# A change to a kernel

A Trainium2 kernel in raw Bass. Each change is traced through the code before it is run; then its result is given, and at the end why.

## The inputs

From the reference program:

~~~python
kernel_name = 'mk_flamingo_gated_d2_seqx_r8_8f09aa'
~~~

The reference program's inputs, by name, type and shape:

~~~text
x: float32 [1, 1024, 128]
ctx_768: float32 [1, 6404, 96]
mask_BxS_bf1: bool [1, 1024]
mask_BxS2_bf1: bool [1, 6404]
g_xattn: float32 [2]
g_ffn: float32 [2]
L0_xattn_Wq: float32 [128, 128]
L0_xattn_Wk: float32 [96, 128]
L0_xattn_Wv: float32 [96, 128]
L0_xattn_W_film_in: float32 [128, 256]
L0_xattn_b_film_in: float32 [256]
L0_xattn_W_film_out: float32 [128, 256]
L0_xattn_b_film_out: float32 [256]
L0_xattn_g_norm_in: float32 [128]
L0_xattn_b_norm_in: float32 [128]
L0_xattn_g_norm_out: float32 [128]
L0_xattn_b_norm_out: float32 [128]
L0_xattn_g_ffn: float32 [128]
L0_xattn_b_ffn: float32 [128]
L0_xattn_W1: float32 [128, 512]
L0_xattn_b1: float32 [512]
L0_xattn_W2: float32 [512, 128]
L0_xattn_b2: float32 [128]
L0_xattn_log_dt: float32 [128]
L0_xattn_A_re: float32 [128, 64]
L0_xattn_A_im: float32 [128, 64]
L0_xattn_C_re: float32 [128, 64]
L0_xattn_C_im: float32 [128, 64]
L0_xattn_D_skip: float32 [128]
L0_xattn_mod_gate: float32 []
L0_ffn_U1: float32 [128, 32]
L0_ffn_V1: float32 [32, 512]
L0_ffn_b1: float32 [512]
L0_ffn_U2: float32 [512, 32]
L0_ffn_V2: float32 [32, 128]
L0_ffn_b2: float32 [128]
L1_xattn_wq: float32 [128, 128]
L1_xattn_bq: float32 [128]
L1_xattn_wk: float32 [96, 128]
L1_xattn_bk: float32 [128]
L1_xattn_wv: float32 [96, 128]
L1_xattn_bv: float32 [128]
L1_xattn_wo: float32 [128, 128]
L1_xattn_bo: float32 [128]
L1_ffn_gate_w: float32 [128, 8]
L1_ffn_gate_b: float32 [8]
L1_ffn_w1: float32 [8, 128, 512]
L1_ffn_b1: float32 [8, 512]
L1_ffn_w2: float32 [8, 512, 128]
L1_ffn_b2: float32 [8, 128]
L1_ffn_ln_g: float32 [128]
L1_ffn_ln_b: float32 [128]
~~~

## The kernel

This version passes the check below. Parts that the changes do not touch are left out, as marked.

~~~python
import numpy as np
import concourse.bass as bass
from concourse import mybir
from contextlib import ExitStack
F32 = mybir.dt.float32
BF16 = mybir.dt.bfloat16
U8 = mybir.dt.uint8
U32 = mybir.dt.uint32
I32 = mybir.dt.int32
ALU = mybir.AluOpType
ACT = mybir.ActivationFunctionType
AX = mybir.AxisListType
P = 128
T = 1024
NT = T // P
TB = 512
NB = T // TB
D = 128
# ... lines 19 to 21 left out
GP = NG * P
# ... lines 23 to 29 left out
HID = 512
RANK = 32
E = 8
# ... lines 33 to 40 left out
LN_EPS = 1e-5
# ... lines 42 to 65 left out
def program(nc, A, whole):
    stage_sems = {}
    stage = [0]
    def S(name):
        if name not in stage_sems:
            stage_sems[name] = nc.alloc_semaphore(name=f"{name}_{stage[0]}")
        return stage_sems[name]
    def next_stage():
# ... lines 74 to 79 left out
        ln_stats.n = 0
    def sb(ctx, name, shape, dt=F32):
        return ctx.enter_context(nc.sbuf_tensor(name, shape, dt))
    SPARE[:] = [whole.enter_context(nc.semaphore("spare"))]
    V, C, M, PL = nc.vector, nc.scalar, nc.tensor, nc.gpsimd
    dchain = Chain(V, S("dve_chain"))
# ... lines 86 to 88 left out
    ps = whole.enter_context(nc.psum_tensor("ps", [P, 8, 512], F32))
# ... lines 90 to 93 left out
    share_rows = nc.dram_tensor("share_rows", [E, T], F32).ap()
    ns_lines = nc.dram_tensor("ns_lines", [LEVELS, H1 * T], BF16).ap()
    mask_line = nc.dram_tensor("mask_line", [3, GP], BF16).ap()
    ident = sb(whole, "ident", [P, P])
# ... lines 98 to 105 left out
    gt = sb(whole, "gt", [P, 4])
    stats = sb(whole, "stats", [P, NT, 6])
    mv = sb(whole, "mv", [P, NT, 2])
    vare = sb(whole, "vare", [P, NT])
    sdev = sb(whole, "sdev", [P, NT])
    rstd = sb(whole, "rstd", [P, NT])
    c_t = sb(whole, "c_t", [P, NT, D])
    q1_parts = nc.dram_tensor("q1_parts", [LEVELS, P, T], BF16).ap()
    def every_tile(row):
        return row[:, :].unsqueeze(1).to_broadcast([P, NT, D])
    def flat(tile):
        return tile[:, :, :].rearrange("p a b -> p (a b)")
    def ln_stats(src, ready, wait=True):
        for t in range(NT):
            V.bn_stats(stats[:, t, :], src[:, t, :]).then_inc(S("ln_stats"), 1)
        ln_stats.n += NT
        V.wait_ge(S("ln_stats"), ln_stats.n)
        for t in range(NT):
            last = V.bn_aggr(mv[:, t, :], stats[:, t, :])
            last.then_inc(S("ln_stats"), 1)
        ln_stats.n += NT
        V.wait_ge(S("ln_stats"), ln_stats.n)
        V.tensor_scalar(vare[:, :], mv[:, :, 1], LN_EPS, None, ALU.add).then_inc(ready, 1)
    ln_stats.n = 0
    def ln_sqrt(count, ready, done):
        C.wait_ge(ready, count)
        C.activation(sdev[:, :], vare[:, :], ACT.Sqrt).then_inc(done, 1)
    def ln_apply(dst, src, done, count, out_sem):
        V.wait_ge(done, count)
        dchain(V.reciprocal(rstd[:, :], sdev[:, :]))
        for t in range(NT):
            V.tensor_scalar(dst[:, t, :], src[:, t, :], mv[:, t, 0:1], rstd[:, t:t + 1],
                            ALU.subtract, ALU.mult).then_inc(out_sem, 1)
    def transpose_tiles(src, bank, done):
        for t in range(NT):
            last = M.transpose(ps[:, bank + t // 4, (t % 4) * P:(t % 4 + 1) * P], src[:, t, :], ident[:, :])
# ... lines 142 to 147 left out
    with ExitStack() as b1:
        xnT = flat(c_t)
# ... lines 150 to 204 left out
        with nc.Block() as block:
            @block.sync
            def _(sp):
                sp.dma_start(x_first[:, :, :], A["x"][0].rearrange("(n p) d -> p n d", p=P)).then_inc(S("x_in"), 16)
                sp.dma_start(ident[:, :], A["ident"]).then_inc(S("w_in"), 16)
# ... lines 210 to 218 left out
                sp.dma_start(dskip[:, :], A["L0_xattn_D_skip"].unsqueeze(0)).then_inc(S("s4_in"), 16)
# ... lines 220 to 265 left out
            def _(pool):
# ... lines 267 to 288 left out
                for i in range(NGROUP):
                    w, r = width(i), i % 2
                    pool.wait_ge(S("k1_h"), i + 1)
                    pchain(PL.tensor_tensor(res1[:, 0:w], k1f[:, r, 0:w], kl1[:, r, 0, 0:w], ALU.subtract))
                    pchain(PL.tensor_copy(kl1[:, r, 1, 0:w], res1[:, 0:w]))
                    PL.tensor_tensor(kl1[:, r, 2, 0:w], res1[:, 0:w], kl1[:, r, 1, 0:w], ALU.subtract)\
# ... lines 295 to 297 left out
            def _(act):
# ... lines 299 to 316 left out
                ln_sqrt(1, S("ln_var"), S("ln_sd"))
# ... lines 318 to 320 left out
                C.copy(xnT[:, :], ps[:, 0:2, :].rearrange("p a b -> p (a b)")).then_inc(S("xnT_sb"), 1)
# ... lines 322 to 327 left out
                for i in range(NGROUP):
                    w, r = width(i), i % 2
                    for n in ([0] if i == 0 else []) + ([i + 1] if i + 1 < NGROUP else []):
# ... lines 331 to 333 left out
                        C.copy(ctxT[:, n % 2, 0:width(n)], ps[0:DC, 4, 0:width(n)]).then_inc(S("ctxT_sb"), 1)
# ... lines 335 to 343 left out
                    C.copy(kl1[:, r, 0, 0:w], k1f[:, r, 0:w]).then_inc(S("k1_h"), 1)
                    C.copy(K0[:, i * GROUP:i * GROUP + w], ps[:, 5, 0:w]).then_inc(S("k0_evac"), 1)
# ... lines 346 to 348 left out
                    C.copy(V0[:, i % VSLOTS, 0:w // P, :],
# ... lines 350 to 368 left out
            def _(dve):
# ... lines 370 to 372 left out
                over_d = lambda t: t.unsqueeze(1).to_broadcast([P, KTAP, D])
                over_steps = steps[:, :].unsqueeze(2).to_broadcast([P, KTAP, D])
# ... lines 375 to 377 left out
                def phases(dst, scratch):
                    ts(table_(scratch), table_(dst), cos_turn[:, 0:1], ROUND, ALU.add, ALU.add)
                    V.scalar_tensor_tensor(table_(dst), table_(scratch), ROUND, table_(dst), ALU.subtract, ALU.subtract)\
                        .then_inc(S("phase_ready"), 1)
                def s4_rates():
# ... lines 383 to 386 left out
                    ts(a(t2), a(t1), ROUND, ROUND, ALU.add, ALU.subtract)
                    V.tensor_tensor(a(tau), a(t1), a(t2), ALU.subtract).then_inc(S("tau_ready"), 1)
                    dve.wait_ge(S("tau_ready"), 1)
                    for half in (slice(0, NS), slice(NS, 2 * NS)):
                        V.tensor_copy(rows[:, 0, half], a(rr)).then_inc(S("rate_rows"), 1)
                        V.tensor_copy(rows[:, 1, half], a(tau)).then_inc(S("rate_rows"), 1)
# ... lines 393 to 401 left out
                def s4_coefficients():
# ... lines 403 to 410 left out
                    tt(a(nr), a(nr), a(t1), ALU.subtract)
# ... lines 412 to 417 left out
                    dchain(V.reciprocal(a(den), a(den)))
# ... lines 419 to 424 left out
                    tt(a(t2), a(t2), a(z), ALU.subtract)
                    tt(a(t2), a(t2), a(den), ALU.mult)
                    for half, sign in ((slice(0, NS), 2.0), (slice(NS, 2 * NS), -2.0)):
                        ts(rows[:, 2, half], a(t1), sign, None, ALU.mult)
                        ts(rows[:, 3, half], a(t2), sign, None, ALU.mult)
                    V.tensor_copy(dt[:, :], dt[:, :]).then_inc(S("rows_ready"), 1)
                def s4_rate_tables():
# ... lines 432 to 435 left out
                    ts(work[:, 0, :], a(turnsA), ROUND, ROUND, ALU.add, ALU.subtract)
                    tt(a(turnsA), a(turnsA), work[:, 0, :], ALU.subtract)
# ... lines 438 to 469 left out
                ln_stats(x_first, S("ln_var"))
                ln_apply(xn_first, x_first, S("ln_sd"), 1, S("xn_ready"))
# ... lines 472 to 521 left out
            def _(pe):
# ... lines 523 to 526 left out
                for b in range(NB):
                    last = M.matmul(ps[:, 2 + b, :], wq0[:, :], xnT[:, b * TB:(b + 1) * TB], start=True, stop=True)
                last.then_inc(S("q_ps"), 1)
                def turn(i):
# ... lines 531 to 533 left out
                    for c in range(width(i) // P):
                        last = M.transpose(ps[0:DC, 4, c * P:(c + 1) * P], ctx_in[:, i % NR, c, :], ident[:, :])
                    last.then_inc(S("ctxT_ps"), 1)
                turn(0)
                for i in range(NGROUP):
# ... lines 539 to 552 left out
                    for c in range(w // P):
                        for bank, cols in zip(v_banks(i), (slice(0, P), slice(P, 2 * P))):
# ... lines 555 to 557 left out
                    if i == PE_AT["rates"]:
                        pe.wait_ge(S("rate_rows"), 4)
                        for k in range(2):
                            last = M.transpose(ps[:, 3, k * D:(k + 1) * D], rows[:, k, :], ident[:, :])
                        last.then_inc(S("rates_ps"), 1)
                    if i == PE_AT["coefficients"]:
                        pe.wait_ge(S("rates_ready"), 1)
                        pe.wait_ge(S("rows_ready"), 1)
                        for k in range(2, 4):
                            last = M.transpose(ps[:, 3, k * D:(k + 1) * D], rows[:, k, :], ident[:, :])
# ... lines 568 to 584 left out
    NI = H0 * NT
# ... lines 586 to 633 left out
    with ExitStack() as b2:
# ... lines 635 to 647 left out
        hidden = sb(b2, "hidden", [P, NI])
# ... lines 649 to 653 left out
        def chunk(c):
            return slice(CUTS[c], CUTS[c + 1])
# ... lines 656 to 684 left out
        with nc.Block() as block:
            @block.tensor
            def _(pe):
# ... lines 688 to 699 left out
                def turn_group(u, j):
# ... lines 701 to 709 left out
                    for c in range(4 * j, min(4 * j + 4, NG)):
                        w = min(P, G - c * P)
                        last = M.transpose(ps[0:w, turn_bank(m), (c % 4) * P:(c % 4 + 1) * P],
                                           both[:, mean_of(u), c * P:c * P + w], ident[:, :])
# ... lines 714 to 753 left out
            def _(act):
                def evac(n, g):
# ... lines 756 to 761 left out
                    C.copy(srow[:, n % SLOTS, g0:g1],
                           ps[:, b:b + -(-(g1 - g0) // 512), :].rearrange("p a b -> p (a b)")[:, 0:g1 - g0])\
                        .then_inc(S("evac"), 1)
                def exp_shift(n):
                    k = n % SLOTS
                    s = slice(k, k + 1)
# ... lines 768 to 777 left out
                def queries(n):
# ... lines 779 to 781 left out
                    rows_ = slice(DH0 * h, DH0 * (h + 1))
                    C.copy(qst[rows_, h, :], Q0[rows_, t * P:(t + 1) * P]).then_inc(S("q_placed"), 1)
                def mean_copy(u, j):
# ... lines 785 to 790 left out
                    if j == NTURN - 1:
                        full, part = n - P, G - (NG - 1) * P
                        C.copy(meanT[:, slot, 0:full], last[:, 0:full]).then_inc(S("meanT_full"), 1)
                        act.wait_ge(S("meanT_full"), u + 1)
                        done = C.copy(meanT[0:part, slot, full:n], last[0:part, full:n])
                    else:
                        done = C.copy(meanT[:, slot, 0:n], last[:, 0:n])
                    done.then_inc(S("evac") if m < IN_TAIL else S("tail_copied"), 1)
                def sums_copy(u):
                    act.wait_ge(S("summed"), (u + 1) * NTURN)
                    C.copy(c_t[:, u, :], ps[:, 7, 0:D]).then_inc(S("c_read"), 1)
# ... lines 802 to 836 left out
            def _(dve):
# ... lines 838 to 843 left out
                def pick(n, k):
# ... lines 845 to 854 left out
                    elif k % 2:
                        r = k // 2
                        dve.wait_ge(S("picked"), done)
                        if k == 1:
                            V.tensor_scalar(hidden[:, n:n + 1], cand[:, b, FEW - 1:FEW], 0.0, None, ALU.add)\
# ... lines 860 to 899 left out
                dchain(V.tensor_tensor(odd2, hidden[:, :], edges[:, :, 2], ALU.max))
                dchain(V.tensor_tensor(odd, odd2, edges[:, :, 1], ALU.is_gt))
                dchain(V.tensor_tensor(odd2, edges[:, :, 0], edges[:, :, 1], ALU.subtract))
# ... lines 903 to 945 left out
    with nc.If(l0_general > 0):
        with ExitStack() as b3:
            row = sb(b3, "row", [P, GP])
# ... lines 949 to 961 left out
            with nc.Block() as block:
                @block.gpsimd
                def _(pool):
# ... lines 965 to 968 left out
                    for h in range(H0):
                        rows_ = slice(DH0 * h, DH0 * (h + 1))
                        PL.tensor_copy(QZ[rows_, h, :], Q0[rows_, 0:T]).then_inc(S("qz"), 1)
# ... lines 972 to 981 left out
                def _(pe):
# ... lines 983 to 991 left out
                    with pe.Fori(0, H0) as h:
                        with pe.Fori(0, NT) as t:
# ... lines 994 to 997 left out
                            for j in range(NBK):
                                scores(h, i, NBK + j)
                                pe.wait_ge(S("g_kept"), i * NBK + j + 2)
                                for c in range(bank_width(j) // P):
                                    last = M.transpose(ps[:, 2 + j % 2, c * P:(c + 1) * P], pg[:, j % 2, c * P:(c + 1) * P],
                                                       ident[:, :])
# ... lines 1004 to 1013 left out
                def _(act):
                    act.sem_inc(S("g_read"), 2)
                    with act.Fori(0, NI) as i:
                        for j in range(NBK):
# ... lines 1018 to 1021 left out
                            C.copy(row[:, j * 512:j * 512 + w], ps[:, j % 2, 0:w]).then_inc(S("g_read"), 1)
# ... lines 1023 to 1032 left out
                def _(dve):
# ... lines 1034 to 1037 left out
                    with dve.Fori(0, H0) as h:
                        with dve.Fori(0, NT) as t:
# ... lines 1040 to 1044 left out
                            for r in range(TOPK // 8):
                                top = t40[:, 8 * r:8 * r + 8]
                                dchain(V.max(top, row[:, :]), before_max=True)
                                dchain(V.match_replace(row[:, :], top, row[:, :], LOWEST), before_max=True)
                            V.tensor_scalar(nmax[:, :], t40[:, 0:1], -1.0, None, ALU.mult).then_inc(S("g_max"), 1)
                            for j in range(NBK):
                                w = bank_width(j)
                                dve.wait_ge(S("g_read"), i * 2 * NBK + NBK + j + 3)
                                V.scalar_tensor_tensor(pg[:, j % 2, 0:w], row[:, j * 512:j * 512 + w], LOWEST,
# ... lines 1054 to 1060 left out
                            dchain(V.reciprocal(zinv[:, :], zinv[:, :]))
# ... lines 1062 to 1064 left out
                            dchain(V.tensor_tensor(tile, tile, junk2[:, :].unsqueeze(1), ALU.add))
# ... lines 1066 to 1070 left out
    NF = HID // P
    xn = sb(whole, "xn", [P, NT, D])
    w1 = sb(whole, "w1", [P, HID])
    w2 = sb(whole, "w2", [P, NF, D])
    b1c = sb(whole, "b1c", [P, NF])
    row6 = {n: sb(whole, "row6_" + n, [P, D]) for n in ("b2", "g_norm_out", "b_norm_out")}
    assert RANK * NF == P
    u1 = sb(whole, "u1", [P, NF, RANK])
    v1w = sb(whole, "v1w", [P, P])
    b1c7 = sb(whole, "b1c7", [P, NF])
    u2 = sb(whole, "u2", [P, NF, RANK])
# ... lines 1082 to 1085 left out
    x_sb = sb(whole, "x_sb", [P, NT, D])
# ... lines 1087 to 1118 left out
    with ExitStack() as b5:
# ... lines 1120 to 1137 left out
        with nc.Block() as block:
            @block.sync
            def _(sp):
                sp.dma_start(xn[:, :, :], xn_rows).then_inc(S("xn_in"), 16)
# ... lines 1142 to 1148 left out
                sp.dma_start(w1[:, :], A["L0_xattn_W1"]).then_inc(S("w1_in"), 16)
                sp.dma_start(w2[:, :, :], A["L0_xattn_W2"].rearrange("(f p) d -> p f d", p=P)).then_inc(S("ffn_in"), 16)
# ... lines 1151 to 1156 left out
                for f in range(NF):
                    four = slice(RANK * f, RANK * (f + 1))
# ... lines 1159 to 1167 left out
                sp.dma_start(x_sb[:, :, :], A["x"][0].rearrange("(n p) d -> p n d", p=P)).then_inc(S("ffn_in"), 16)
# ... lines 1169 to 1171 left out
                sp.wait_ge(S("ffn_in"), 16 * (6 + 9 + 3 * (NF - 1)))
            @block.tensor
            def _(pe):
# ... lines 1175 to 1177 left out
                for part in range(2):
                    for half in range(2):
                        bank = ps[:, 2 + 2 * part + half, :]
                        if half == 0:
# ... lines 1182 to 1186 left out
                        last = M.matmul(bank, dft[:, FK1 + part, :], taps[:, 4 * half:4 * half + 4, :],
# ... lines 1188 to 1201 left out
                for half in range(2):
                    pe.wait_ge(S("xf_ready"), 4 * half + 4)
                    for part in range(2):
                        last = M.matmul(ps[:, SPECX_BANK[half] + part, :], dft[:, FX + part, :],
                                        xf[:, 4 * half:4 * half + 4, :], start=True, stop=True)
# ... lines 1207 to 1209 left out
                for f in range(NF):
                    last = M.matmul(ps[:, 6, f:f + 1], w1[:, f * P:(f + 1) * P], gbf[:, 1:2], start=True, stop=True)
# ... lines 1212 to 1214 left out
                for n, m in enumerate(reversed(range(NT))):
                    for k, table in enumerate((IFS, IFI, IFN)):
                        pe.wait_ge(S("prod_ready"), 3 * n + k + 1)
                        for half in range(2):
                            lo_, hi_ = max(m, 4 * half), 4 * half + 4
# ... lines 1220 to 1222 left out
                            last = M.matmul(ps[:, half, (lo_ - 4 * half) * D:(hi_ - 4 * half) * D],
                                            dft[:, table, :], prod[:, n % 2, k, lo_ - m:hi_ - m, :],
                                            start=not started[half], stop=end, skip_group_check=True)
                            started[half] = True
                    last.then_inc(S("prod_used"), 1)
            @block.scalar
            def _(act):
# ... lines 1230 to 1233 left out
                C.copy(cT5[:, :], flat(ps[:, 0:2, :])).then_inc(S("cT5_ready"), 1)
                ln_sqrt(1, S("ln_in_var"), S("ln_in_sd"))
# ... lines 1236 to 1243 left out
                for part in range(2):
                    act.wait_ge(S("spec_k_ps"), part + 1)
                    C.copy(spec_k[:, part, :, :].rearrange("p b c -> p (b c)"), flat(ps[:, 2 + 2 * part:4 + 2 * part, :]))\
                        .then_inc(S("spec_k_ready"), 1)
                for half in range(2):
                    act.wait_ge(S("spec_x_ps"), half + 1)
                    C.copy(spec_x[:, :, 4 * half:4 * half + 4, :].rearrange("p a b c -> p a (b c)"),
                           ps[:, SPECX_BANK[half]:SPECX_BANK[half] + 2, :]).then_inc(S("spec_x_ready"), 1)
                act.wait_ge(S("b1_ps"), 1)
                C.activation(w1[:, :], w1[:, :], ACT.Identity, scale=gbf[:, 0:1]).then_inc(S("w1_scaled"), 1)
                ln_sqrt(1, S("ln_f_var"), S("ln_f_sd"))
            @block.gpsimd
            def _(pool):
                pool.wait_ge(S("spec_k_ready"), 2)
                PL.tensor_tensor(dif_k[:, :, :], spec_k[:, 1, :, :], spec_k[:, 0, :, :], ALU.subtract).then_inc(S("k_sums"), 1)
                PL.tensor_tensor(sum_k[:, :, :], spec_k[:, 1, :, :], spec_k[:, 0, :, :], ALU.add).then_inc(S("k_sums"), 1)
            @block.vector
            def _(dve):
# ... lines 1262 to 1265 left out
                ln_stats(xn, S("ln_in_var"))
# ... lines 1267 to 1277 left out
                dchain(V.reciprocal(rstd[:, :], sdev[:, :]))
                for t in range(NT + 2):
# ... lines 1280 to 1283 left out
                    if 1 <= t <= NT:
                        dve.wait_ge(S("film_read"), t)
                        V.scalar_tensor_tensor(xf[:, t - 1, :], xn[:, t - 1, :], mv[:, t - 1, 0:1], film[:, t - 1, 0, :],
                                               ALU.subtract, ALU.mult).then_inc(S("xf_scaled"), 1)
                    if t >= 2:
                        dve.wait_ge(S("xf_scaled"), t - 1)
                        V.scalar_tensor_tensor(xf[:, t - 2, :], xf[:, t - 2, :], rstd[:, t - 2:t - 1], film[:, t - 2, 1, :],
                                               ALU.mult, ALU.add).then_inc(S("xf_ready"), 1)
                dve.wait_ge(S("film_read"), NT)
                dchain(V.tensor_tensor(film[:, :, 3, :], film[:, :, 3, :], w(xn), ALU.add))
                dve.wait_ge(S("k_sums"), 2)
                for r, m in enumerate(reversed(range(NT))):
# ... lines 1296 to 1303 left out
                    for k, (xs, ks) in enumerate(factors):
                        V.tensor_tensor(prod[:, r % 2, k, 0:n, :], xs, ks.unsqueeze(1).to_broadcast([P, n, D]), ALU.mult)\
                            .then_inc(S("prod_ready"), 1)
                dve.wait_ge(S("b1_ps"), 1)
                dchain(V.tensor_tensor(b1c[:, :], b1c[:, :], ps[:, 6, 0:NF], ALU.add))
# ... lines 1309 to 1311 left out
                ln_stats(xt, S("ln_f_var"))
                ln_apply(xf, xt, S("ln_f_sd"), 1, S("xl_ready"))
        with nc.Block() as block:
# ... lines 1315 to 1318 left out
            def _(act):
                act.wait_ge(S("xfT_ps"), 1)
                C.copy(wT[:, :], flat(ps[:, 0:2, :])).then_inc(S("wT_ready"), 1)
# ... lines 1322 to 1324 left out
    def load_query_lines(sp, queries_in):
        for par in range(2):
            r0 = 64 * par + ROW1
            sp.dma_start(Q1v[r0:r0 + LEVELS, :, par, :],
                         mask_line[1, 0:T].unsqueeze(0).unsqueeze(0).to_broadcast([LEVELS, H1 // 2, T])).then_inc(queries_in, 16)
            sp.dma_start(Q1v[r0 + LEVELS:r0 + LEVELS + 1, :, par, :],
                         mask_line[2:3, 0:T].unsqueeze(1).to_broadcast([1, H1 // 2, T])).then_inc(queries_in, 16)
# ... lines 1332 to 1337 left out
    with ExitStack() as b6:
        hid = sb(b6, "hid", [P, NB, NF, TB])
        yo = sb(b6, "yo", [P, NT, D])
        with nc.Block() as block:
            @block.tensor
            def _(pe):
                for tb in range(NB):
                    for f in range(NF):
                        if tb:
                            pe.wait_ge(S("hid6"), (tb - 1) * NF + f + 1)
                        M.matmul(ps[:, f, :], w1[:, f * P:(f + 1) * P], wT[:, tb * TB:(tb + 1) * TB],
                                 start=True, stop=True).then_inc(S("hid6_ps"), 1)
                for t in range(NT):
                    pe.wait_ge(S("hid6"), (t // 4 + 1) * NF)
                    for f in range(NF):
                        last = M.matmul(ps[:, 4 + t // 4, (t % 4) * P:(t % 4 + 1) * P],
                                        hid[:, t // 4, f, (t % 4) * P:(t % 4 + 1) * P], w2[:, f, :],
                                        start=f == 0, stop=f == NF - 1)
                last.then_inc(S("out6_ps"), 1)
                pe.wait_ge(S("xn6"), NT)
                transpose_tiles(xn, 0, S("xn6T_ps"))
            @block.scalar
            def _(act):
                C.activation(gt[:, :], gates[:, :], ACT.Tanh).then_inc(S("gt_ready"), 1)
                for u in range(NB * NF):
                    act.wait_ge(S("hid6_ps"), u + 1)
                    C.activation(hid[:, u // NF, u % NF, :], ps[:, u % NF, :], ACT.Gelu,
                                 bias=b1c[:, u % NF:u % NF + 1]).then_inc(S("hid6"), 1)
                ln_sqrt(1, S("ln_o_var"), S("ln_o_sd"))
                ln_sqrt(1, S("ln_x1_var"), S("ln_x1_sd"))
                act.wait_ge(S("xn6T_ps"), 1)
                C.copy(wT[:, :], flat(ps[:, 0:2, :])).then_inc(S("wT6"), 1)
            @block.vector
            def _(dve):
                w = lambda t: t[:, :, :]
                dchain(V.tensor_tensor(w(xt), w(xt), every_tile(row6["b2"]), ALU.add))
                dve.wait_ge(S("gt_ready"), 1)
                for n in ("g_norm_out", "b_norm_out"):
                    dchain(V.tensor_scalar(row6[n][:, :], row6[n][:, :], gt[:, 0:1], None, ALU.mult))
                dchain(V.tensor_tensor(w(x_sb), w(x_sb), every_tile(row6["b_norm_out"]), ALU.add))
                dve.wait_ge(S("out6_ps"), 1)
                dchain(V.tensor_tensor(w(xt), ps[:, 4:6, :].rearrange("p a (b d) -> p (a b) d", d=D), w(xt), ALU.add))
                ln_stats(xt, S("ln_o_var"))
                ln_apply(yo, xt, S("ln_o_sd"), 1, S("yo_ready"))
                dve.wait_ge(S("yo_ready"), NT)
                dchain(V.tensor_tensor(w(yo), w(yo), every_tile(row6["g_norm_out"]), ALU.mult))
                dchain(V.tensor_tensor(w(x_sb), w(x_sb), w(yo), ALU.add))
                ln_stats(x_sb, S("ln_x1_var"))
                ln_apply(xn, x_sb, S("ln_x1_sd"), 1, S("xn6"))
    with ExitStack() as b7:
        lowT = sb(b7, "lowT", [P, T])
        lowT2 = sb(b7, "lowT2", [P, T])
        hid = sb(b7, "hid7", [P, NB, NF, TB])
# ... lines 1391 to 1399 left out
        with nc.Block() as block:
# ... lines 1401 to 1409 left out
            def _(pe):
                for tb in range(NB):
                    last = M.matmul(ps[:, 6 + tb, :], u1[:, :, :].rearrange("p f r -> p (f r)"), wT[:, tb * TB:(tb + 1) * TB], start=True, stop=True)
                last.then_inc(S("low_ps"), 1)
                pe.wait_ge(S("low_sb"), 1)
                for tb in range(NB):
                    for f in range(NF):
                        if tb:
                            pe.wait_ge(S("hid7"), (tb - 1) * NF + f + 1)
                        four = slice(RANK * f, RANK * (f + 1))
                        M.matmul(ps[:, f, :], v1w[four, :], lowT[four, tb * TB:(tb + 1) * TB],
                                 start=True, stop=True, tile_position=(RANK * f, 0)).then_inc(S("hid7_ps"), 1)
                for tb in range(NB):
                    pe.wait_ge(S("hid7"), (tb + 1) * NF)
                    for f in range(NF):
                        last = M.matmul(ps[RANK * f:RANK * (f + 1), 6 + tb, :], u2[:, f, :], hid[:, tb, f, :],
# ... lines 1426 to 1433 left out
                transpose_tiles(xn, 0, S("xn7T_ps"))
                pe.wait_ge(S("wT7"), 1)
                for tb in range(NB):
                    last = M.matmul(ps[:, 2 + tb, :], wq1[:, :], wT[:, tb * TB:(tb + 1) * TB], start=True, stop=True)
                last.then_inc(S("q1_ps"), 1)
                pe.wait_ge(S("bound_ready"), 1)
                M.matmul(ps[0:1, 6, 0:P], bound[:, :], ident[:, :], start=True, stop=True).then_inc(S("bound_ps"), 1)
                pe.wait_ge(S("qsel_in"), 16)
                for j in range(H1 // 2):
                    four = slice(32 * (j // 2), 32 * (j // 2 + 1))
# ... lines 1444 to 1446 left out
                    for lv in range(LEVELS):
                        pe.wait_ge(S("q1_split"), lv + 1)
                        for tb in range(NB):
                            last = M.matmul(ps[:, 2 * (j % QP) + tb, :], qsel[four, j % 2, lv, :],
                                            ql[four, lv, tb * TB:(tb + 1) * TB], start=lv == 0, stop=lv == LEVELS - 1,
# ... lines 1452 to 1457 left out
            def _(act):
                act.wait_ge(S("low_ps"), 1)
                C.copy(lowT[:, :], flat(ps[:, 6:8, :])).then_inc(S("low_sb"), 1)
                for u in range(NB * NF):
                    act.wait_ge(S("hid7_ps"), u + 1)
                    C.activation(hid[:, u // NF, u % NF, :], ps[:, u % NF, :], ACT.Gelu_apprx_tanh,
                                 bias=b1c7[:, u % NF:u % NF + 1]).then_inc(S("hid7"), 1)
                act.wait_ge(S("low_ps"), 2)
                C.copy(lowT2[:, :], flat(ps[:, 6:8, :])).then_inc(S("low_sb"), 1)
                ln_sqrt(1, S("ln_x2_var"), S("ln_x2_sd"))
                act.wait_ge(S("xn7T_ps"), 1)
                C.copy(wT[:, :], flat(ps[:, 0:2, :])).then_inc(S("wT7"), 1)
                act.wait_ge(S("q1_ps"), 1)
                act.wait_ge(S("bq1s"), 1)
                C.activation(qs[:, :], flat(ps[:, 2:4, :]), ACT.Identity, bias=bq1s[:, 0:1], scale=SC1).then_inc(S("q1_sb"), 1)
                act.wait_ge(S("qline_in"), 16)
                half = slice(0, P // 2)
                for j in range(H1 // 2):
                    act.wait_ge(S("q1_turned"), j + 1)
                    C.activation(Q1[half, 2 * j, :], flat(ps[half, 2 * (j % QP):2 * (j % QP) + 2, :]), ACT.Identity,
                                 bias=qline[half, 0:1]).then_inc(S("q1_low"), 1)
            @block.vector
            def _(dve):
                w = lambda t: t[:, :, :]
                V.tensor_scalar(bq1s[:, :], bq1[:, :], SC1, None, ALU.mult).then_inc(S("bq1s"), 1)
                dchain(V.tensor_scalar(b2r[:, :], b2r[:, :], gt[:, 2:3], None, ALU.mult))
                dchain(V.tensor_tensor(w(x_sb), w(x_sb), every_tile(b2r), ALU.add))
                dve.wait_ge(S("out7_ps"), 1)
                dchain(V.scalar_tensor_tensor(flat(x_sb), ps[:, 4:6, :].rearrange("p a b -> p (a b)"), gt[:, 2:3], flat(x_sb), ALU.mult, ALU.add))
                ln_stats(x_sb, S("ln_x2_var"))
                ln_apply(xn, x_sb, S("ln_x2_sd"), 1, S("xn7"))
# ... lines 1489 to 1494 left out
                dchain(V.tensor_tensor(qs[:, :], qs[:, :], ql[:, 0, :], ALU.subtract))
                V.tensor_copy(ql[:, 1, :], qs[:, :]).then_inc(S("q1_split"), 1)
                dve.wait_ge(S("q1_split"), 2)
                V.tensor_tensor(ql[:, 2, :], qs[:, :], ql[:, 1, :], ALU.subtract).then_inc(S("q1_split"), 1)
                dve.wait_ge(S("qline_in"), 16)
                half = slice(P // 2, P)
                for j in range(H1 // 2):
                    dve.wait_ge(S("q1_turned"), j + 1)
                    V.tensor_scalar(Q1[half, 2 * j + 1, :], flat(ps[half, 2 * (j % QP):2 * (j % QP) + 2, :]),
                                    qline[half, 0:1], None, ALU.add).then_inc(S("q1_high"), 1)
# ... lines 1505 to 1510 left out
    with nc.If(l1_general > 0):
        with ExitStack() as b7g:
# ... lines 1513 to 1521 left out
            with nc.Block() as block:
# ... lines 1523 to 1553 left out
                def _(pe):
                    pe.wait_ge(S("g1_first"), 16 * (16 + 2 * (8 + KIN + VIN)))
                    for half in range(2):
                        if half:
                            pe.wait_ge(S("g1_late"), 16 * 2 * (KIN + VIN))
                        with pe.Fori(0, HALF) as i:
                            n = i + half * HALF
# ... lines 1561 to 1570 left out
                    M.transpose(ps[:, 7, 0:P], nshift[:, :], ident[:, :]).then_inc(S("nsT_ps"), 1)
                @block.scalar
                def _(act):
                    act.wait_ge(S("nsT_ps"), 1)
                    C.copy(nsT[:, :], ps[:, 7, 0:P]).then_inc(S("nsT_sb"), 1)
                @block.vector
                def _(dve):
# ... lines 1578 to 1590 left out
                    gchain(V.tensor_tensor(nsR[:, :], nsT[:, :], nsl[:, 0, :], ALU.subtract))
                    gchain(V.tensor_copy(nsl[:, 1, :], nsR[:, :]))
                    V.tensor_tensor(nsl[:, 2, :], nsR[:, :], nsl[:, 1, :], ALU.subtract).then_inc(S("nsl_ready"), 1)
    next_stage()
    with ExitStack() as b8:
# ... lines 1596 to 1600 left out
        NPASS = NQ * NB
        NTILE = 4 * REGULAR + 1
        NSUM = REGULAR + 1
        ex1 = sb(b8, "ex1", [P, NHELD * NBANK, TB])
        power = sb(b8, "power", [P, 2 * BATCH, TB])
        score, whole_, part = (sb(b8, name, [P, TB]) for name in ("score", "whole_part", "part"))
# ... lines 1607 to 1630 left out
        with nc.Block() as block:
# ... lines 1632 to 1635 left out
            def _(sp):
                for quad in range(2, NQ):
                    sp.wait_ge(S("scored1"), (quad - 1) * NB * NU)
                    sp.wait_ge(S("summed1"), (quad - 1) * NB * NSUM)
                    load_quad(sp, quad, S(f"k1_in{quad % 2}"), S(f"v1_in{quad % 2}"))
            @block.tensor
            def _(pe):
                def score_tile(w, out, col, g, hh):
                    quad, tb = divmod(w, NB)
                    rows_ = slice(64 * (hh % 2), 64 * (hh % 2) + ROWS1)
                    keys = slice(g * P, (g + 1) * P) if g < FULL1 else slice(g * P, g * P + LEFT)
                    return M.matmul(out, K1[rows_, quad % 2, hh // 2, keys], Q1[rows_, 4 * quad + hh, tb * TB:(tb + 1) * TB],
                                    start=True, stop=True, tile_position=(64 * (hh % 2), col))
                def scores(w, u):
                    quad, tb = divmod(w, NB)
                    if quad >= 2 and tb == 0 and u == 0:
# ... lines 1652 to 1667 left out
                def values(w, g):
                    quad = w // NB
                    if g == 0:
                        if quad >= 2 and w % NB == 0:
# ... lines 1672 to 1674 left out
                    for j in range(4):
# ... lines 1676 to 1679 left out
                        else:
                            left = slice(LEFT * j, LEFT * (j + 1))
# ... lines 1682 to 1684 left out
                def own_values(w, b):
                    quad = w // NB
# ... lines 1687 to 1719 left out
            def _(dve):
                def read_sums(w):
                    quad, tb = divmod(w, NB)
                    dve.wait_ge(S("power_used"), (w + 1) * BATCHES)
                    dve.wait_ge(S("summed1"), (w + 1) * NSUM)
                    for j in range(4):
                        V.tensor_copy(o1[32 * j:32 * j + VW, quad, tb * TB:(tb + 1) * TB],
                                      ps[32 * j:32 * j + VW, 6 + w % 2, :]).then_inc(S("o1_read"), 1)
                def power_of_two(w, i):
# ... lines 1729 to 1736 left out
                    dchain(V.scalar_tensor_tensor(part[:, :], whole_[:, :], ROUND2, score[:, :], ALU.subtract, ALU.subtract))
# ... lines 1738 to 1740 left out
                    bits = whole_[:, :].bitcast(I32)
                    dchain(V.tensor_scalar(bits, bits, 23, None, ALU.logical_shift_left))
                    if m // BATCH >= 2:
                        dve.wait_ge(S("power_used"), m // BATCH - 1)
                    V.scalar_tensor_tensor(power[:, m % (2 * BATCH), :], poly[:, :], POWER[0], whole_[:, :], ALU.add, ALU.mult)\
                        .then_inc(S("powered"), 1)
                dve.wait_ge(S("o1_zero"), 1)
                for w in range(NPASS):
                    if w:
                        read_sums(w - 1)
                    for i in range(NOWN):
                        power_of_two(w, i)
                read_sums(NPASS - 1)
    q1s.close()
    k1s.close()
    moe = ExitStack()
    gw = sb(moe, "gw", [P, E])
# ... lines 1758 to 1763 stand in the diff
    row10 = {n: sb(moe, "row10_" + n, [P, D]) for n in ("ln_g", "ln_b")}
    with ExitStack() as b9:
        wo = sb(b9, "wo", [P, D])
        bo = sb(b9, "bo", [P, D])
        rs = sb(b9, "rs", [P, NT, H1])
        on = sb(b9, "on", [P, NT, H1, DH1])
        onT = sb(b9, "onT", [P, T])
        with nc.Block() as block:
            @block.sync
            def _(sp):
                sp.dma_start(wo[:, :], A["L1_xattn_wo"]).then_inc(S("b9_in"), 16)
                sp.dma_start(bo[:, :], A["L1_xattn_bo"].partition_broadcast(P)).then_inc(S("b9_in"), 16)
                sp.dma_start(gw[:, :], A["L1_ffn_gate_w"]).then_inc(S("moe_in"), 16)
                sp.dma_start(gb[:, :], A["L1_ffn_gate_b"].partition_broadcast(P)).then_inc(S("moe_in"), 16)
                sp.dma_start(experts[:, :], A["steps"][0:E].partition_broadcast(P)).then_inc(S("moe_in"), 16)
                sp.dma_start(b2e[:, :], A["L1_ffn_b2"]).then_inc(S("moe_in"), 16)
                for e in range(E):
                    sp.dma_start(b1c[:, e, :], A["L1_ffn_b1"][e].rearrange("(f p) -> p f", p=P),
# ... lines 1782 to 1791 stand in the diff
                    for quad in range(NQ):
                        last = M.transpose(ps[:, t, quad * P:(quad + 1) * P], o1[:, quad, t * P:(t + 1) * P], ident[:, :])
                    last.then_inc(S("o1T_ps"), 1)
                pe.wait_ge(S("on_ready"), NT)
                for t in range(NT):
                    last = M.transpose(ps[:, t // 4, (t % 4) * P:(t % 4 + 1) * P],
                                       on[:, t, :, :].rearrange("p h v -> p (h v)"), ident[:, :])
                last.then_inc(S("onT_ps"), 1)
                pe.wait_ge(S("onT"), 1)
                pe.wait_ge(S("b9_in"), 32)
                for t in range(NT):
                    last = M.matmul(ps[:, 4 + t // 4, (t % 4) * P:(t % 4 + 1) * P], onT[:, t * P:(t + 1) * P], wo[:, :],
                                    start=True, stop=True)
                last.then_inc(S("out9_ps"), 1)
                pe.wait_ge(S("xn9"), NT)
                transpose_tiles(xn, 0, S("xn9T_ps"))
            @block.scalar
            def _(act):
                act.wait_ge(S("onT_ps"), 1)
                C.copy(onT[:, :], flat(ps[:, 0:2, :])).then_inc(S("onT"), 1)
                ln_sqrt(1, S("ln_x3_var"), S("ln_x3_sd"))
                act.wait_ge(S("xn9T_ps"), 1)
                C.copy(wT[:, :], flat(ps[:, 0:2, :])).then_inc(S("wT9"), 1)
            @block.vector
            def _(dve):
                for t in range(NT):
                    dve.wait_ge(S("o1T_ps"), t + 1)
                    rows_ = ps[:, t, :].rearrange("p (h v) -> p h v", v=32)
                    dchain(V.reciprocal(rs[:, t, :], rows_[:, :, DH1]))
                    V.tensor_tensor(on[:, t, :, :], rows_[:, :, 0:DH1],
                                    rs[:, t, :].unsqueeze(2).to_broadcast([P, H1, DH1]), ALU.mult).then_inc(S("on_ready"), 1)
                w = lambda t: t[:, :, :]
                dve.wait_ge(S("b9_in"), 32)
                dchain(V.tensor_scalar(bo[:, :], bo[:, :], gt[:, 1:2], None, ALU.mult))
                dchain(V.tensor_tensor(w(x_sb), w(x_sb), every_tile(bo), ALU.add))
                dve.wait_ge(S("out9_ps"), 1)
                dchain(V.scalar_tensor_tensor(flat(x_sb), ps[:, 4:6, :].rearrange("p a b -> p (a b)"), gt[:, 1:2], flat(x_sb), ALU.mult, ALU.add))
                ln_stats(x_sb, S("ln_x3_var"))
                ln_apply(xn, x_sb, S("ln_x3_sd"), 1, S("xn9"))
    next_stage()
    with ExitStack() as b10:
        lg, lw = sb(b10, "lg", [P, NT, E]), sb(b10, "lw", [P, NT, E])
        t8 = sb(b10, "t8", [P, NT, 8])
        i8 = sb(b10, "i8", [P, NT, 8], U32)
        i8f = sb(b10, "i8f", [P, NT, 2])
        keep, keep2 = sb(b10, "keep", [P, NT, E]), sb(b10, "keep2", [P, NT, E])
        pr = sb(b10, "pr", [P, NT, E])
        psum_ = sb(b10, "psm", [P, NT])
        pT = sb(b10, "pT", [E, T])
        shares = sb(b10, "shares", [P, E, T])
# ... lines 1842 to 1849 stand in the diff
                sp.wait_ge(S("pT_ready"), 1)
                sp.dma_start(share_rows, pT[:, :]).then_inc(S("share_out"), 16)
# ... lines 1852 to 1860 stand in the diff
                    last = M.matmul(ps[:, 0, t * E:(t + 1) * E], wT[:, t * P:(t + 1) * P], gw[:, :], start=True, stop=True)
# ... lines 1862 to 1867 stand in the diff
                        elif f == 0:
                            pe.wait_ge(S("logits_read"), 1)
                        M.matmul(ps[:, f, :], w1[:, e, f * P:(f + 1) * P], wT[:, tb * TB:(tb + 1) * TB],
                                 start=True, stop=True).then_inc(S("hidm_ps"), 1)
                hidden(0)
                pe.wait_ge(S("pr_ready"), 1)
# ... lines 1874 to 1895 stand in the diff
                C.activation(pr[:, :, :], lw[:, :, :], ACT.Exp).then_inc(S("pr_exp"), 1)
                act.wait_ge(S("pT_ps"), 1)
                C.copy(pT[:, :], flat(ps[0:E, 4:6, :])).then_inc(S("pT_ready"), 1)
                for j in range(NJ):
                    e, tb = divmod(j, NB)
                    for f in range(NF):
                        act.wait_ge(S("hidm_ps"), j * NF + f + 1)
# ... lines 1903 to 1911 stand in the diff
                over_e = lambda t: t.unsqueeze(2).to_broadcast([P, NT, E])
                dve.wait_ge(S("logits_ps"), 1)
                dchain(V.tensor_tensor(w(lg), ps[:, 0, 0:NT * E].rearrange("p (t e) -> p t e", e=E),
                                       gb[:, :].unsqueeze(1).to_broadcast([P, NT, E]), ALU.add))
                V.tensor_scalar(w(lg), w(lg), float(1 / 0.9), None, ALU.mult).then_inc(S("logits_read"), 1)
                dve.wait_ge(S("logits_read"), 1)
                for t in range(NT):
                    V.max(t8[:, t, :], lg[:, t, :]).then_inc(S("t8"), 1)
                dve.wait_ge(S("t8"), NT)
                V.tensor_tensor(w(lw), w(lg), over_e(t8[:, :, 0]), ALU.subtract).then_inc(S("lw_ready"), 1)
                for t in range(NT):
                    V.max_index(i8[:, t, :], t8[:, t, :], lg[:, t, :]).then_inc(S("i8"), 1)
                dve.wait_ge(S("i8"), NT)
                dchain(V.tensor_copy(w(i8f), i8[:, :, 0:2]))
                each = experts[:, :].unsqueeze(1).to_broadcast([P, NT, E])
                dchain(V.tensor_tensor(w(keep), each, over_e(i8f[:, :, 0]), ALU.is_equal))
                dchain(V.tensor_tensor(w(keep2), each, over_e(i8f[:, :, 1]), ALU.is_equal))
                dchain(V.tensor_tensor(w(keep), w(keep), w(keep2), ALU.add))
                dve.wait_ge(S("pr_exp"), 1)
                dchain(V.tensor_tensor(w(pr), w(pr), w(keep), ALU.mult))
# ... lines 1932 to 1937 stand in the diff
                    dve.wait_ge(S("hidm"), (j + 1) * NF)
                    if j >= 2:
# ... lines 1940 to 1955 stand in the diff
def constants():
    n = 2 * P
    om = 2 * np.pi * (np.arange(P) + 0.5) / n
    j = np.arange(P)
    fx = np.exp(-1j * np.outer(j, om))
    fk1 = np.exp(-1j * np.outer(P - 1 + j, om))
    fk0 = np.exp(-1j * np.outer(j - 1, om))
    fk0[0] = 0
    inv = np.exp(1j * np.outer(om, P - 1 + j)) / P
    dft = np.stack([fx.real, fx.imag, fk0.real, fk0.imag, fk1.real, fk1.imag, inv.real - inv.imag, -inv.real, -inv.imag], axis=1)
    row1, levels = 6 * DH1, (0, 0, 0, 1, 1, 2)
    qsel = np.zeros((P, 2, LEVELS, P), np.float32)
    qline = np.zeros(P, np.float32)
    for a in range(2):
        qline[64 * a + row1 + LEVELS] = 1
        for r, lv in enumerate(levels):
            for d in range(DH1):
# ... lines 1973 to 1975 left out
    return {"qsel": qsel.reshape(P, -1), "qline": qline, "ident": np.eye(P, dtype=np.float32), "steps": np.arange(KTAP, dtype=np.float32),
# ... lines 1977 to 1994 left out
~~~

## The check

Each version is built for the chip and then run in the instruction-level simulator with its race detector on. The run must end, and the outputs must be finite and agree with the reference within bounds. A version can fail by a data race, a semaphore race, a deadlock, NaN or inf, wrong values, a read of memory that it has not written, or a refusal by the build. The simulator fills memory that was never written with NaN and refuses most reads of bytes that still belong to an earlier tile. The race detector takes semaphore waits and drains, with what follows from them, as order. Queue order serves between TensorE's matmuls and transposes, except in the row-tile case below; on another engine it does not order a compute instruction's write after an earlier compute instruction's read, whatever the distance. It also counts as data races, when nothing orders them, two engines on one PSUM bank and 32-partition quadrant, reads included; two matmuls from different row tiles of one tiling mode into one bank and quadrant; and two Pool instructions in which different Q7 cores both read or both write the same 16 partitions, the cores being counted from each operand's start partition. A wait on an engine's compute instruction covers its earlier compute instructions. Most reads of SBUF or PSUM bytes last written under another tensor's name are refused, padding included.

## Change 1, to the kernel above

~~~diff
--- before.py
+++ after.py
@@ -1758,6 +1758,7 @@
     gb = sb(moe, "gb", [P, E])
     w1 = sb(moe, "w1m", [P, E, HID])
     w2 = sb(moe, "w2m", [P, E, NF, D])
+    w1_first, w1_rest, w2_first, w2_rest = (moe.enter_context(nc.semaphore(n)) for n in ("w1_first", "w1_rest", "w2_first", "w2_rest"))
     b1c = sb(moe, "b1m", [P, E, NF])
     b2e = sb(moe, "b2m", [E, D])
     experts = sb(moe, "experts", [P, E])
@@ -1782,10 +1783,11 @@
                                  allow_slow_non_contiguous=True).then_inc(S("moe_in"), 16)
                 for n, tile in row10.items():
                     sp.dma_start(tile[:, :], A["L1_ffn_" + n].partition_broadcast(P)).then_inc(S("moe_in"), 16)
-                sp.dma_start(w1[:, :, :], A["L1_ffn_w1"].rearrange("e d f -> d e f")).then_inc(S("moe_in"), 16)
-                sp.dma_start(w2[:, :, :, :].rearrange("p e f d -> p (e f) d"),
-                             A["L1_ffn_w2"].rearrange("e (f p) d -> p (e f) d", p=P)).then_inc(S("moe_in"), 16)
-                sp.wait_ge(S("moe_in"), 16 * (4 + E + 2 + 2))
+                for experts_, in_w1, in_w2 in ((slice(0, 1), w1_first, w2_first), (slice(1, E), w1_rest, w2_rest)):
+                    sp.dma_start(w1[:, experts_, :], A["L1_ffn_w1"][experts_].rearrange("e d f -> d e f")).then_inc(in_w1, 16)
+                    sp.dma_start(w2[:, experts_, :, :].rearrange("p e f d -> p (e f) d"),
+                                 A["L1_ffn_w2"][experts_].rearrange("e (f p) d -> p (e f) d", p=P)).then_inc(in_w2, 16)
+                sp.wait_ge(S("moe_in"), 16 * (4 + E + 2))
             @block.tensor
             def _(pe):
                 for t in range(NT):
@@ -1842,8 +1844,8 @@
         hid = sb(b10, "hidm", [P, 2, NF, TB])
         hidp = sb(b10, "hidp", [P, 2, NF, TB])
         oT = sb(b10, "oT", [P, T])
-        oo = sb(b10, "oo", [P, NT, D])
         NJ = E * NB
+        HT = NT // NB
         with nc.Block() as block:
             @block.sync
             def _(sp):
@@ -1852,9 +1854,11 @@
                 sp.wait_ge(S("share_out"), 16)
                 for e in range(E):
                     sp.dma_start(shares[:, e, :], share_rows[e, :].partition_broadcast(P)).then_inc(S(f"share_in{e}"), 16)
-                sp.wait_ge(S("x4_ready"), 1)
-                sp.dma_start(A["out"][0].rearrange("(n p) d -> p n d", p=P), x_sb[:, :, :]).then_inc(S("stored"), 16)
-                sp.wait_ge(S("stored"), 16)
+                for tb in range(NB):
+                    sp.wait_ge(S("x4_ready"), tb + 1)
+                    sp.dma_start(A["out"][0, tb * TB:(tb + 1) * TB, :].rearrange("(n p) d -> p n d", p=P),
+                                 x_sb[:, tb * HT:(tb + 1) * HT, :]).then_inc(S("stored"), 16)
+                sp.wait_ge(S("stored"), 16 * NB)
             @block.tensor
             def _(pe):
                 for t in range(NT):
@@ -1862,6 +1866,8 @@
                 last.then_inc(S("logits_ps"), 1)
                 def hidden(j):
                     e, tb = divmod(j, NB)
+                    if tb == 0 and e < 2:
+                        pe.wait_ge(w1_rest if e else w1_first, 16)
                     for f in range(NF):
                         if j:
                             pe.wait_ge(S("hidm"), (j - 1) * NF + f + 1)
@@ -1874,22 +1880,28 @@
                 for t in range(NT):
                     last = M.transpose(ps[0:E, 4 + t // 4, (t % 4) * P:(t % 4 + 1) * P], pr[:, t, :], ident[:, :])
                 last.then_inc(S("pT_ps"), 1)
+                hidden(1)
+                pe.wait_ge(S("pT_ready"), 1)
+                for tb in range(NB):
+                    M.matmul(ps[:, 6 + tb, :], b2e[:, :], pT[:, tb * TB:(tb + 1) * TB], start=True, stop=False)
+                def rows_back(tb):
+                    pe.wait_ge(S("oT"), tb + 1)
+                    for t in range(HT):
+                        last = M.transpose(ps[:, 4 + tb, t * P:(t + 1) * P], oT[:, tb * TB + t * P:tb * TB + (t + 1) * P], ident[:, :])
+                    last.then_inc(S("oo_ps"), 1)
                 for j in range(NJ):
                     e, tb = divmod(j, NB)
-                    if j + 1 < NJ:
+                    if 1 < j + 1 < NJ:
                         hidden(j + 1)
                     pe.wait_ge(S("hidp"), j + 1)
+                    if tb == 0 and e < 2:
+                        pe.wait_ge(w2_rest if e else w2_first, 16)
                     for f in range(NF):
-                        M.matmul(ps[:, 6 + tb, :], w2[:, e, f, :], hidp[:, j % 2, f, :], start=e == 0 and f == 0, stop=False)\
+                        if j == NJ - 1 and f == NF - 1:
+                            rows_back(0)
+                        M.matmul(ps[:, 6 + tb, :], w2[:, e, f, :], hidp[:, j % 2, f, :], start=False, stop=e == E - 1 and f == NF - 1)\
                             .then_inc(S("outm"), 1)
-                pe.wait_ge(S("pT_ready"), 1)
-                for tb in range(NB):
-                    last = M.matmul(ps[:, 6 + tb, :], b2e[:, :], pT[:, tb * TB:(tb + 1) * TB], start=False, stop=True)
-                last.then_inc(S("oT_ps"), 1)
-                pe.wait_ge(S("oT"), 1)
-                for t in range(NT):
-                    last = M.transpose(ps[:, 4 + t // 4, (t % 4) * P:(t % 4 + 1) * P], oT[:, t * P:(t + 1) * P], ident[:, :])
-                last.then_inc(S("oo_ps"), 1)
+                rows_back(1)
             @block.scalar
             def _(act):
                 act.wait_ge(S("lw_ready"), 1)
@@ -1903,9 +1915,11 @@
                         if j >= 2:
                             act.wait_ge(S("hidp"), j - 1)
                         C.activation(hid[:, j % 2, f, :], ps[:, f, :], ACT.Gelu, bias=b1c[:, e, f:f + 1]).then_inc(S("hidm"), 1)
-                act.wait_ge(S("oT_ps"), 1)
-                C.copy(oT[:, :], flat(ps[:, 6:8, :])).then_inc(S("oT"), 1)
-                ln_sqrt(1, S("ln_m_var"), S("ln_m_sd"))
+                for tb in range(NB):
+                    act.wait_ge(S("outm"), (NJ - NB + tb + 1) * NF)
+                    C.copy(oT[:, tb * TB:(tb + 1) * TB], ps[:, 6 + tb, :]).then_inc(S("oT"), 1)
+                    act.wait_ge(S("ln_m_var"), tb + 1)
+                    C.activation(sdev[:, tb * HT:(tb + 1) * HT], vare[:, tb * HT:(tb + 1) * HT], ACT.Sqrt).then_inc(S("ln_m_sd"), 1)
             @block.vector
             def _(dve):
                 w = lambda t: t[:, :, :]
@@ -1932,6 +1946,9 @@
                 dchain(V.reduce_sum(psum_[:, :], w(pr), AX.X))
                 dchain(V.reciprocal(psum_[:, :], psum_[:, :]))
                 V.tensor_tensor(w(pr), w(pr), over_e(psum_[:, :]), ALU.mult).then_inc(S("pr_ready"), 1)
+                for n in ("ln_g", "ln_b"):
+                    dchain(V.tensor_scalar(row10[n][:, :], row10[n][:, :], gt[:, 3:4], None, ALU.mult))
+                dchain(V.tensor_tensor(w(x_sb), w(x_sb), every_tile(row10["ln_b"]), ALU.add))
                 for j in range(NJ):
                     e, tb = divmod(j, NB)
                     dve.wait_ge(S(f"share_in{e}"), 16)
@@ -1940,16 +1957,26 @@
                         dve.wait_ge(S("outm"), (j - 1) * NF)
                     V.tensor_tensor(hidp[:, j % 2, :, :], hid[:, j % 2, :, :],
                                     shares[:, e, tb * TB:(tb + 1) * TB].unsqueeze(1).to_broadcast([P, NF, TB]), ALU.mult).then_inc(S("hidp"), 1)
-                for n in ("ln_g", "ln_b"):
-                    dchain(V.tensor_scalar(row10[n][:, :], row10[n][:, :], gt[:, 3:4], None, ALU.mult))
-                dchain(V.tensor_tensor(w(x_sb), w(x_sb), every_tile(row10["ln_b"]), ALU.add))
-                dve.wait_ge(S("oo_ps"), 1)
-                dchain(V.tensor_copy(w(oo), ps[:, 4:6, :].rearrange("p a (b d) -> p (a b) d", d=D)))
-                ln_stats(oo, S("ln_m_var"))
-                ln_apply(xn, oo, S("ln_m_sd"), 1, S("xn10"))
-                dve.wait_ge(S("xn10"), NT)
-                dchain(V.tensor_tensor(w(xn), w(xn), every_tile(row10["ln_g"]), ALU.mult))
-                V.tensor_tensor(w(x_sb), w(x_sb), w(xn), ALU.add).then_inc(S("x4_ready"), 1)
+                for tb in range(NB):
+                    half = slice(tb * HT, (tb + 1) * HT)
+                    row = lambda n: row10[n][:, :].unsqueeze(1).to_broadcast([P, HT, D])
+                    dve.wait_ge(S("oo_ps"), tb + 1)
+                    rows_ = ps[:, 4 + tb, :].rearrange("p (t d) -> p t d", d=D)
+                    for t in range(HT):
+                        V.bn_stats(stats[:, tb * HT + t, :], rows_[:, t, :]).then_inc(S("stats_m"), 1)
+                    dve.wait_ge(S("stats_m"), (tb + 1) * HT)
+                    for t in range(tb * HT, (tb + 1) * HT):
+                        V.bn_aggr(mv[:, t, :], stats[:, t, :]).then_inc(S("mv_m"), 1)
+                    dve.wait_ge(S("mv_m"), (tb + 1) * HT)
+                    V.tensor_scalar(vare[:, half], mv[:, half, 1], LN_EPS, None, ALU.add).then_inc(S("ln_m_var"), 1)
+                    dve.wait_ge(S("ln_m_sd"), tb + 1)
+                    dchain(V.reciprocal(rstd[:, half], sdev[:, half]))
+                    for t in range(HT):
+                        V.tensor_scalar(xn[:, tb * HT + t, :], rows_[:, t, :], mv[:, tb * HT + t, 0:1],
+                                        rstd[:, tb * HT + t:tb * HT + t + 1], ALU.subtract, ALU.mult).then_inc(S("xn10"), 1)
+                    dve.wait_ge(S("xn10"), (tb + 1) * HT)
+                    dchain(V.tensor_tensor(xn[:, half, :], xn[:, half, :], row("ln_g"), ALU.mult))
+                    V.tensor_tensor(x_sb[:, half, :], x_sb[:, half, :], xn[:, half, :], ALU.add).then_inc(S("x4_ready"), 1)
     next_stage()
     moe.close()
     oq.close()
~~~

### Trace

**Step 1. Hunks in order.**
- Four semaphores w1_first, w1_rest, w2_first, w2_rest are taken on `moe`.
- b9 sync: the w1 and w2 loads split into expert 0 and experts 1..7, each on its own semaphore. The closing `moe_in` wait drops by two DMAs.
- b10: `oo` goes, `HT = NT // NB` = 4.
- b10 sync: the output store is split by half, `x4_ready` 1 and 2, `stored` 32.
- b10 tensor: `hidden` waits on w1 semaphores. `hidden(1)` is hoisted. The bias matmuls move first with start=True in banks 6, 7. `rows_back(tb)` transposes oT into bank 4+tb.
- b10 scalar: copies of bank 6+tb into halves of oT, and Sqrt on halves.
- b10 vector: the row10 and x_sb work moves before the expert loop. A per-half layer norm reads PSUM directly.

**Step 2. Loads and their waits.** `moe_in` now receives gw, gb, experts, b2e (4), b1 (E = 8), row10 (2): 14 DMAs, and the wait is `16 * (4 + E + 2)` = 224. These agree. w1 and w2 may still be in flight when b9 ends. Who waits? `hidden(0)` has e=0, tb=0 and waits w1_first 16. `hidden(1)` reads e=0 only. `hidden(2)`, called at j=1, has e=1, tb=0 and waits w1_rest. Values at j=0 wait w2_first, and at j=2 w2_rest. From e=2 on, the earlier wait on the same engine covers the reads. Each semaphore carries one DMA, so 16 can mean only that DMA, which is what the Trainium skill's DMA page requires of a completion wait.

**Step 3. Semaphores across the stage change.** Would `S` have been usable here? `next_stage()` lies between the load and the PE wait, and `S` names carry `stage[0]`. The four new ones are not made through `S`, so the name read in b10 is the same Python object that b9 increments. Lines 74 to 79 are left out, so what is cleared there is not visible. `moe.close()` comes after b10. The destinations w1m, w2m are held by `moe` until then, so no other tensor takes those bytes in between.

**Step 4. Shapes of the split loads.** `w2[:, experts_, :, :]` with 1 or 7 experts merges e and f: the e step is NF·D = 512 elements and the f step 128, so the merge is regular. On the DRAM side e steps 512·128 and f steps 128·128, also mergeable. Both sides have 4 or 28 rows of 128. w1 gives [128, 1 or 7, 512] on both sides. Legal.

**Step 5. PE start-up order.** `hidden(0)` fills banks 0–3. The pT transposes go to banks 4, 5. `hidden(1)` at f=0 waits hidm 1, which ACT gives after waiting `pT_ps` and copying pT. `pT_ps` is incremented ahead of `hidden(1)`, so ACT can pass. Next comes `pT_ready` 1, then the bias matmuls. In the loop j=0 has `1 < 1` false, so hidden(1) is not issued twice; j=1 issues hidden(2), j=14 issues hidden(15), j=15 none. The hidm_ps order is still 0..15. ACT for j=2 waits hidp 1, which DVE gives from hidm 4 and share_in0. No cycle.

**Step 6. Accumulation flags.** Could dropping `start=e == 0 and f == 0` leave an unstarted group? Bank 6 gets a start=True bias matmul writing 128 partitions (D) by 512 columns, and bank 7 likewise. Under the PSUM page of the Trainium skill that clears the whole bank for the written quadrants and then sets the bits. Every w2 matmul then adds over the same region. Stop falls at j=14 (bank 6) and j=15 (bank 7), at f=3. b2e has 8 contraction rows and w2 has 128. Between the bias and the first w2 matmul PE waits hidp 1, and that product depends on later ACT and DVE work, but does that prove the bias finished? The matmul page states that matmuls complete in program order; both operands begin at partition 0, so neither sits on another row tile's start. b2e is covered by moe_in and pT by pT_ready.

**Step 7. outm counts.** Only w2 matmuls increment it, 4 per j, 64 in all. ACT waits `(NJ - NB + tb + 1) * NF`: 60 for tb=0, 64 for tb=1. 60 means j=14 is complete, the last writer of bank 6. DVE waits (j-1)·4: for j=2, 4, so hidp slot 0 has been read. For j=15 it is 56, so j=13 is finished and slot 1 is free.

**Step 8. `rows_back(0)` inside the last group.** At j=15, f=3, PE has issued 63 increments and waits oT 1. ACT needs 60 plus its own Gelu work, all of which precedes. ACT copies bank 6 while PE may still run f=0..2 into bank 7: different banks. The transposes write bank 4, so bank 7's bits are untouched and f=3 still adds. ACT then waits ln_m_var 1, which needs DVE on oo_ps 1, just given. DVE waits ln_m_sd 1, which ACT gives. ACT then waits outm 64, PE having gone on after rows_back(0). `rows_back(1)` waits oT 2. The chain ends without a cycle.

**Step 9. Banks 4, 5 in the tail.** ACT's pT read of banks 4, 5 is ordered by `pT_ready` before PE goes on. DVE reads bank 4 after oo_ps 1 while PE fills bank 5: separate banks. Neither is rewritten afterwards. ACT reads bank 7 while DVE reads bank 4. No collision.

**Step 10. Vector half norm.** tb=0 touches tiles 0..3 of stats, mv, vare, sdev, rstd, xn, and tb=1 tiles 4..7. stats_m waits 4, 8 and mv_m 4, 8; ln_m_var 1, 2. The reciprocal is chained, and xn10 waits 4, 8. Every same-engine read after write has a wait, which the vector page demands. Does tb=1 overwrite something tb=0 still reads? All slices are disjoint. `V.bn_stats` and `V.tensor_scalar` each take one PSUM tensor, with pointer scalars in SBUF, and write SBUF. That is legal.

**Step 11. Moved x_sb and row10 work.** row10 was loaded under moe_in, and gt was written in b6. The x_sb add is chained, and the final add for each half reads it long after. No PE or ACT instruction shown in b10 reads x_sb. The ln_g scaling occurs once.

**Step 12. Store and removals.** Half tb sends tiles 4tb..4tb+3 to tokens 512tb onward, matching oT's columns `tb * TB + t * P`. x4_ready has one increment per half, and the store of half 0 is disjoint from DVE's write of half 1. `stored` is read only at its full total of 32. The removed `oT_ps` wait left together with its increment; `oo` has no remaining reader. Space falls by 4 KiB.

**Step 13. Weighing.** No fault was found. The riskiest new access is the first read of w1 and w2 by PE after their loads outlive b9; `pe.wait_ge(w1_rest if e else w1_first, 16)` and its w2 twin close it. What remains is the unseen stage reset and the interleaved transposes, which sit in another bank. The forecast is a pass.

Verdict before the run: it passes the check (chance of passing: 87 in 100).

### Result

The version passed the check.

## Why change 1 passed

A near version failed with a data race:

~~~text
RaceCondition: Single-core race (core 0)
READ(w2m) without proper synchronization with prior op WRITE(w2m) that updates w2_rest to 16, but this READ only waited on w2_rest >= 0 since its last clear or decrement (21 increments before that are not counted).
Prior Instruction I-18542 :  SP DMACopy out=[dt.float32@w2m_set+512:[[4096, 128], [128, 28], [1, 128]]] in=[dt.float32@in_L1_ffn_w2_set+65536:[[512, 32], [16384, 28], [1, 512]]] queue=qSPDynamicHW mode=Copy oob_is_err=True cce_op=AluOpType.bypass single_packet=False dst_dge_shape=(262144, 4, 512, 28, 1048576, 32, 0, 1) ant_dge_precooked=False  update:S[w2_rest]+=16
[cut]
~~~

From that version to this one:

~~~diff
--- before.py
+++ after.py
@@ -1895,4 +1895,6 @@
                         hidden(j + 1)
                     pe.wait_ge(S("hidp"), j + 1)
+                    if tb == 0 and e < 2:
+                        pe.wait_ge(w2_rest if e else w2_first, 16)
                     for f in range(NF):
                         if j == NJ - 1 and f == NF - 1:
~~~

The place where it could most easily have broken is the expert weights. Before the change b9's closing wait covered both loads: `sp.wait_ge(S("moe_in"), 16 * (4 + E + 2 + 2))`. Now that wait leaves them out, so they can still be in flight when b10's matmuls begin, and only TensorE's own waits order them. For w2 that is `pe.wait_ge(w2_rest if e else w2_first, 16)`, met at j=0 (e=0) and j=2 (e=1); later experts follow on the same engine after the second wait.

The near version lacks exactly that pair of lines. Its message names the write as the DMA with `out=...w2m_set+512` and 28 rows, which is `w2[:, experts_, :, :]` for experts 1 to 7 (7 × 4 = 28), updating w2_rest to 16. The READ of w2m waited only on `w2_rest >= 0`. The reading instruction is cut from the message; likely it is the w2 matmul at e=1. `pe.wait_ge(S("hidp"), j + 1)` orders the activations and says nothing of this DMA.

The deciding rule comes from the message and from the Trainium skill's DMA page: on a DMA's own semaphore only the full increment of 16, not a partial count, shows that its data has landed. Each new semaphore carries one DMA, so 16 has one meaning.

The trace in hindsight. The forecast was right. Step 2 decided it: it found that the loads outlive b9 and matched each first read to its semaphore; step 13 named the same waits as the riskiest place. The counts hold: 14 `moe_in` DMAs make 224, `outm` reaches 64, and 60 closes bank 6. Step 3 rests partly on left-out lines, what `next_stage()` clears; the pass settles that doubt for the simulator, as it does the interleaved transposes of step 8. No chip run is shown.

To carry over. When a load is taken out of a block's closing wait so that it can run on into the next block, check that the engine that first reads each part waits for that part's DMA semaphore at its full count, or is ordered behind that load by what follows from waits and drains.
